# A change to a kernel

A Trainium2 kernel in raw Bass. Each change is traced through the code before it is run; then its result is given, and at the end why.

## The inputs

From the reference program:

~~~python
kernel_name = 'mk_seq_postln_d1_jaxref_r8_3e4078'
~~~

The reference program's inputs, by name, type and shape:

~~~text
L0_attn_x: float32 [4, 1024, 128]
L0_attn_Wq: float32 [128, 128]
L0_attn_bq: float32 [128]
L0_attn_Wk: float32 [128, 128]
L0_attn_bk: float32 [128]
L0_attn_Wv: float32 [128, 128]
L0_attn_bv: float32 [128]
L0_attn_Wo: float32 [128, 128]
L0_attn_bo: float32 [128]
L0_ffn_wq: float32 [128, 128]
L0_ffn_wk: float32 [128, 128]
L0_ffn_wv: float32 [128, 128]
L0_ffn_wo: float32 [128, 128]
L0_ffn_w_router: float32 [128, 8]
L0_ffn_wg: float32 [8, 128, 384]
L0_ffn_wu: float32 [8, 128, 384]
L0_ffn_wd: float32 [8, 384, 128]
L0_ffn_g1: float32 [128]
L0_ffn_g2: float32 [128]
~~~

## The kernel

This version passes the check below. Parts that the changes do not touch are left out, as marked.

~~~python
from contextlib import ExitStack
import numpy as np
import concourse.bass as bass
from concourse import mybir
F32 = mybir.dt.float32
BF16 = mybir.dt.bfloat16
I32 = mybir.dt.int32
ALU = mybir.AluOpType
ACT = mybir.ActivationFunctionType
AX = mybir.AxisListType
P = 128
B, T, D = 4, 1024, 128
NT = T // P
H, HD = 16, 8
G, J = 4, 4
HALF = 512
# ... lines 17 to 32 left out
CHUNKS = G * NT
# ... lines 34 to 42 left out
PIECES = score_pieces()
# ... lines 44 to 47 left out
E_ROPE, E_V, E_MAX = 13, 18, 25
A_JOBS = (32, 33, 34, 35, 36, 37, 38, 39, 44, 45, 46)
A_EXP, A_MAX0, A_PHI = 40, 41, 42
MAX_IN_EXPERTS = 57
A_MAX, MAX_ATT_STEPS = 2, 27
E_FINAL, F_STEPS = 30, 5
def max_plan():
    where = [("experts", n, MAX_IN_EXPERTS * (n - E_MAX + 1) / (UNITS - E_MAX)) for n in range(E_MAX, UNITS)]
    rest = G * len(PIECES) - MAX_IN_EXPERTS
    where += [("attend", n, MAX_IN_EXPERTS + rest * (n + 1 - A_MAX) / MAX_ATT_STEPS) for n in range(A_MAX, A_JOBS[0])]
    plan, done, turn = {}, 0, None
    for phase, n, target in where:
# ... lines 60 to 68 left out
        if finished:
            assert phase == "attend" and n + 3 < finished * NS
# ... lines 71 to 74 left out
def ring_plan():
    items = []
    for phase, n in [("experts", n) for n in range(UNITS)] + [("attend", n) for n in range(A_JOBS[0])]:
# ... lines 78 to 80 left out
        if phase == "attend" and n >= 2 and STEPS[(n - 2) % NS][3]:
            items.append(("out", n))
    return {item: i for i, item in enumerate(items)}
RING = ring_plan()
NR = len(RING)
BANKS = 3
def block_program(nc, x_rows, x_cols, attn_w, cols, rows, consts, consts_b, stack_rows, rope, w_router,
                  wg, wu, wd, out):
    with ExitStack() as ctx:
        def sb(name, shape, dt=F32):
            return ctx.enter_context(nc.sbuf_tensor(name, shape, dt))
        def sem(name):
            return ctx.enter_context(nc.semaphore(name))
# ... lines 94 to 98 left out
        COLS = sb("COLS", [P, 4])
# ... lines 100 to 107 left out
        PARTS = sb("PARTS", [P, 2, 3, HALF], BF16)
        TERMS = sb("TERMS", [P, 2, HALF])
        SRC = sb("SRC", [P, 2, HALF])
        REM = sb("REM", [P, 2, HALF])
        PHI_QT = sb("PHI_QT", [P, T])
# ... lines 113 to 130 left out
        SM = sb("SM", [P, 20, NT])
# ... lines 132 to 135 left out
        PS = ctx.enter_context(nc.psum_tensor("PS", [P, 8, HALF], F32))
        q_parts = nc.dram_tensor("q_parts", (H, 3, HD, T), BF16).ap()
        k_parts = nc.dram_tensor("k_parts", (H, 3, HD, T), BF16).ap()
        max_parts = nc.dram_tensor("max_parts", (3, J, T), BF16).ap()
        weights_loaded = sem("weights_loaded")
        moe_weights_loaded = sem("moe_weights_loaded")
        ones_loaded = sem("ones_loaded")
        setup_done, psum_cleared = sem("setup_done"), sem("psum_cleared")
        xt_loaded, x_loaded = sem("xt_loaded"), sem("x_loaded")
        x_used, xt_used = sem("x_used"), sem("xt_used")
        part1_done, rem_done, part2_done = sem("part1_done"), sem("rem_done"), sem("part2_done")
# ... lines 147 to 153 stand in the diff
        o_copied, o_turned, o_normed = sem("o_copied"), sem("o_turned"), sem("o_normed")
        lot_full, lot_copied, lwo_full = sem("lot_full"), sem("lot_copied"), sem("lwo_full")
        lnormed, lnt_full, lnt_copied = sem("lnormed"), sem("lnt_full"), sem("lnt_copied")
        sot_full, sot_copied, swo_full = sem("sot_full"), sem("sot_copied"), sem("swo_full")
        h_done, squares_done = sem("h_done"), sem("squares_done")
        snormed, snt_full, snt_copied = sem("snormed"), sem("snt_full"), sem("snt_copied")
        rope_full, rope_read, rope_added = sem("rope_full"), sem("rope_read"), sem("rope_added")
        v_full, v_copied = sem("v_full"), sem("v_copied")
        piece_full, ring_read = sem("piece_full"), sem("ring_read")
        negmax_ready, mparts_ready, mparts_stored = sem("negmax_ready"), sem("mparts_ready"), sem("mparts_stored")
        max_loaded = [sem(f"max_loaded_{g}") for g in range(G)]
        st_full, exp_done, p_masked, pv_done = sem("st_full"), sem("exp_done"), sem("p_masked"), sem("pv_done")
        router_full, router_read, gap_ready, gap_exp = (sem("router_full"), sem("router_read"), sem("gap_ready"),
                                                       sem("gap_exp"))
        gu_full, silu_done, hid_done, y_full, y_added = (sem("gu_full"), sem("silu_done"), sem("hid_done"),
                                                        sem("y_full"), sem("y_added"))
        out_ready, out_stored = sem("out_ready"), sem("out_stored")
        pool_waits, sp_waits = sem("pool_waits"), sem("sp_waits")
# ... lines 172 to 178 left out
        def half(n):
            return slice((n % 2) * HALF, (n % 2 + 1) * HALF)
# ... lines 181 to 193 left out
        def _(sp):
# ... lines 195 to 197 left out
            x_tiles = x_rows.rearrange("(b t p) d -> b p t d", b=B, p=P)
            x_batches = x_cols.rearrange("p (b t) -> b p t", b=B)
# ... lines 200 to 202 left out
            def store_parts(b, which):
                for n in range(4):
                    dst = q_parts if n < 2 else k_parts
                    wait_then(parts_ready, (b * 2 + which) * 4 + n + 1)
                    for i in range(3):
                        part = i if n < 2 else 2 - i
                        sp.dma_start(dst[:, part, :, half(n)],
                                     PARTS[:, n % 2, i, :]).then_inc(parts_stored[n % 2], 16)
            def load_stacks(b, which, free):
                for slot in range(2):
                    wait_then(parts_stored[slot], 48 * ((b * 2 + which) * 2 + 3))
# ... lines 214 to 226 left out
            def load_max(b, g):
# ... lines 228 to 232 left out
                src = max_parts.rearrange("i (j o) t -> o i j t", o=2)
                for o in range(2):
                    sp.dma_start(QS[64 * o + ROWS:64 * o + ROWS + 3, 2 * g:2 * g + 2, :],
                                 src[o]).then_inc(max_loaded[g], 16)
# ... lines 237 to 242 left out
            def softmax_inputs(b):
                store_parts(b, 1)
                load_stacks(b, 1, lambda g: (lpv_done, (b + 1) * CHUNKS))
                load_max(b, 0)
            def attend(b):
                for g in range(1, G):
                    load_max(b, g)
            def batch(b, more):
                attend(b)
# ... lines 252 to 263 left out
            sp.dma_start(COLS[:, :], cols).then_inc(weights_loaded, 16)
# ... lines 265 to 271 left out
            sp.dma_start(KS[ROWS:ROWS + 3, 0:H:2, :], stack_rows[1]).then_inc(ones_loaded, 16)
            sp.dma_start(KS[64 + ROWS:64 + ROWS + 3, 1:H:2, :], stack_rows[1]).then_inc(ones_loaded, 16)
# ... lines 274 to 281 left out
            with sp.Fori(0, B - 2) as b:
                batch(b, True)
            batch(B - 2, False)
            attend(B - 1)
            store(B - 1)
            sp.wait_ge(out_stored, 16 * B + 16)
        @block.tensor
        def _(pe):
            def project(b, r, first):
                bank = 5 + r % 2
                if r < 4:
                    if r == 0:
                        pe.wait_ge(xt_loaded, 16 * (b + 1))
# ... lines 295 to 306 stand in the diff
                        last = nc.tensor.matmul(PS[:, bank, m * 256:m * 256 + 256], XT[:, tile(2 * (r - 4) + m)],
                                                W[:, W_KL:W_KL + 2 * D], start=True, stop=True)
                    last.then_inc(nat_full, 1)
                else:
                    if r == 8:
                        pe.wait_ge(kv_inputs, b + 1)
                        pe.sem_inc(xt_used, 1)
                    if r == 10:
                        pe.wait_ge(kv_added, b * 3 + 1)
                    tiles = range(3 * (r - 8), min(3 * (r - 8) + 3, NT - 1))
                    for m, t in enumerate(tiles):
                        last = nc.tensor.matmul(PS[:, bank, m * 144:m * 144 + 144], PHI_K[:, t, :],
                                                VL[:, t, :, :], start=True, stop=True)
                    last.then_inc(kv_full, 1)
            def linear_scores(b, n):
# ... lines 322 to 324 left out
                if n >= 3:
                    pe.wait_ge(ls_copied, b * CHUNKS + n - 2)
# ... lines 327 to 330 left out
            def linear_outputs(b, n, first):
                g, c = n // NT, n % NT
                u = n // 4
                cols = slice((c % 4) * P, (c % 4 + 1) * P)
                pe.wait_ge(ls_masked, b * CHUNKS + n + 1)
                if c % 4 == 0:
                    if u >= 2:
                        pe.wait_ge(o_copied, b * 16 + u - 1)
                    elif u == 0 and not first:
                        pe.wait_ge(o_copied, b * 16)
                for j in range(J):
                    last = nc.tensor.matmul(PS[32 * j:32 * j + HD + 1, 4 + u % 2, cols], VL[:, c, 4 * g + j, :],
                                            WORK[:, n % 4, tile(j)], start=True, stop=(c == 0),
                                            tile_position=(0, 32 * j))
                if c:
                    for j in range(J):
                        last = nc.tensor.matmul(PS[32 * j:32 * j + HD + 1, 4 + u % 2, cols],
                                                STATE[:, c, 4 * g + j, :], PHI_QT[:, tile(c)],
                                                start=False, stop=True, tile_position=(0, 32 * j))
                last.then_inc(lpv_done, 1)
            def turn_outputs(b, u, item=None):
# ... lines 352 to 354 left out
                bank = 7 if item is None else ring_bank(b, item)
                for t in range(4):
                    last = nc.tensor.transpose(PS[:, bank, tile(t)], OCOPY[:, u % 2, tile(t)], eye)
                last.then_inc(o_turned, 1)
            def turn_rows(src, banks, full):
                for t in range(NT):
                    last = nc.tensor.transpose(PS[:, banks[t // 4], tile(t % 4)], src[:, t, :], eye)
                    if t % 4 == 3:
                        last.then_inc(full, 1)
            def rows_times(src, w, banks, full):
                for t in range(NT):
                    last = nc.tensor.matmul(PS[:, banks[t // 4], tile(t % 4)], src[:, tile(t)], w,
# ... lines 367 to 392 left out
            def max_pieces(b, pieces):
                for g, i in pieces:
# ... lines 395 to 399 left out
                    bank = ring_bank(b, ("piece", g, i))
                    for m, j in enumerate(heads):
                        last = nc.tensor.matmul(PS[:, bank, m * n:(m + 1) * n], QS[:, 2 * g + j // 2, tile(qt)],
                                                KS[:, 4 * g + j, k0:k0 + n], start=True, stop=not causal)
                        if causal:
                            last = nc.tensor.matmul(PS[:, bank, (m + 1) * n - P:(m + 1) * n], eye_b, bias_b,
                                                    start=False, stop=True)
                    last.then_inc(piece_full, 1)
            def turn_max(b, g):
# ... lines 409 to 411 left out
                bank = ring_bank(b, ("max", g))
                nc.tensor.transpose(PS[0:J * NT, bank, 0:P], NMAX[:, :], eye).then_inc(piece_full, 1)
            def prepare(b, n, first):
                if n == E_TURN:
                    turn_outputs(b, 7)
                if n == E_OT:
                    pe.wait_ge(o_normed, b * 16 + 9)
                    if not first:
                        pe.wait_ge(router_read, b)
                    turn_rows(ONORM, (5, 6), lot_full)
                if n == E_WO:
                    pe.wait_ge(lot_copied, b * 2 + 2)
                    rows_times(XAT, W[:, W_OL:W_OL + D], (5, 6), lwo_full)
                if n == E_NT:
                    pe.wait_ge(lnormed, b + 1)
                    turn_rows(NRM, (5, 6), lnt_full)
                if E_ROPE <= n < E_ROPE + 4:
                    m = n - E_ROPE
                    if m == 0:
                        pe.wait_ge(lnt_copied, b * 2 + 2)
                    else:
                        pe.wait_ge(rope_read, b * 4 + m)
                    w, wr = (W_Q, W_QR) if m < 2 else (W_K, W_KR)
                    nc.tensor.matmul(PS[:, 5, :], W[:, w:w + D], XAT[:, half(m)], start=True, stop=True)
                    nc.tensor.matmul(PS[:, 6, :], W[:, wr:wr + D], XAT[:, half(m)],
                                     start=True, stop=True).then_inc(rope_full, 1)
                if n == E_V:
                    pe.wait_ge(rope_read, b * 4 + 4)
                    rows_times(XAT, W[:, W_V:W_V + D], (5, 6), v_full)
                turn, pieces, _ = PLAN.get(("experts", n), NOTHING)
                turn_max(b, turn)
                max_pieces(b, pieces)
# ... lines 444 to 453 left out
            def values(b, at):
                g, (qb, kt, first, final) = at // NS, STEPS[at % NS]
# ... lines 456 to 459 left out
                if first:
# ... lines 461 to 464 left out
                for j in range(J):
                    last = nc.tensor.matmul(PS[32 * j:32 * j + HD + 1, 4, q0:HALF], VS[:, kt, 4 * g + j, :],
                                            probs[:, at % 2, j, 0:n], start=first, stop=final,
                                            tile_position=(0, 32 * j))
                last.then_inc(pv_done, 1)
            def attend(b, beside):
                for at in range(ATT):
                    if at % NS == 0:
                        pe.wait_ge(max_loaded[at // NS], 32 * (b + 1))
                    turn, pieces, _ = PLAN.get(("attend", at), NOTHING)
                    scores(b, at, 0)
                    early = 0 if turn is not None else len(pieces) // 2
                    late = len(pieces) if turn is None else 0
                    max_pieces(b, pieces[:early])
                    scores(b, at, 1)
                    max_pieces(b, pieces[early:late])
                    if at:
                        values(b, at - 1)
                    turn_max(b, turn)
                    max_pieces(b, pieces[late:])
                    if finished_half(at - 2) is not None:
                        turn_outputs(b, finished_half(at - 2), ("out", at) if ("out", at) in RING else None)
                    if beside and at in A_JOBS:
                        project(b + 1, A_JOBS.index(at), False)
                values(b, ATT - 1)
            def gate_up(b, n):
# ... lines 491 to 493 left out
                bank = 2 * (n % 2)
                nc.tensor.matmul(PS[:, bank, :], WG[:, e, tile(ht)], XNT[:, half(tb)], start=True, stop=True)
                nc.tensor.matmul(PS[:, bank + 1, :], WU[:, e, tile(ht)], XNT[:, half(tb)],
# ... lines 497 to 501 left out
                    for ht in range(HT):
                        last = nc.tensor.matmul(PS[:, 4, tile(t)], hidden[:, m % 2, ht, tile(t)],
                                                WD[:, (m % E) * HT + ht, :], start=(ht == 0), stop=(ht == HT - 1))
                last.then_inc(y_full, 1)
            def linear(b, soft):
# ... lines 507 to 518 stand in the diff
                    gate_up(b, n)
                    if n % HT == 1 and n > HT:
                        down(b, n // HT - 1)
                    if beside:
                        prepare(b + 1, n, False)
                down(b, 2 * E - 1)
            pe.wait_ge(psum_cleared, 1)
            pe.wait_ge(weights_loaded, 16 * 7)
            for r in range(len(A_JOBS)):
                project(0, r, True)
            linear(0, False)
            for n in range(UNITS):
                prepare(0, n, True)
            pe.wait_ge(moe_weights_loaded, 48)
            with pe.Fori(0, B - 1) as b:
                attend(b, True)
                linear(b + 1, True)
                experts(b, True)
            attend(B - 1, False)
            for n in (L_TURN, L_OT, L_WO, L_NT, L_ROUTER):
                soft_output(B - 1, n)
# ... lines 540 to 568 stand in the diff
            def copy_outputs(u, bank):
                nc.scalar.copy(OCOPY[:, u % 2, :], PS[:, bank, :]).then_inc(o_copied, 1)
            def copy_turned(b, dst, banks, full, done, scale=None):
                for n in range(2):
                    act.wait_ge(full, b * 2 + n + 1)
                    if scale is None:
                        nc.scalar.copy(dst[:, half(n)], PS[:, banks[n], :]).then_inc(done, 1)
                    else:
                        nc.scalar.activation(dst[:, half(n)], PS[:, banks[n], :], ACT.Copy,
                                             scale=scale).then_inc(done, 1)
            def soft_output(b, n):
# ... lines 580 to 584 left out
                if n == L_NT:
                    copy_turned(b, XNT, (3, 6), snt_full, snt_copied, COLS[:, 3:4])
                if n == L_GAP:
                    act.wait_ge(gap_ready, b + 1)
                    nc.scalar.activation(SM[:, 5, :], SM[:, 4, :], ACT.Exp).then_inc(gap_exp, 1)
            def linear(b, soft):
                for n in range(CHUNKS):
                    act.wait_ge(ls_full, b * CHUNKS + n + 1)
# ... lines 593 to 616 stand in the diff
                        last = nc.scalar.copy(VS[:, 4 * m:4 * m + 4, :, 0:HD],
                                              PS[:, 5 + m, :].rearrange("p (t h e) -> p t h e", t=4, h=H))
                    last.then_inc(v_copied, 1)
            def attend(b, beside):
                for at in range(ATT):
                    _, n = queries_of(at)
                    for pair in range(2):
                        act.wait_ge(st_full, b * 2 * ATT + 2 * at + pair + 1)
                        if at >= 2 and pair == 0:
                            act.wait_ge(pv_done, b * G * NS + at - 1)
                        nc.scalar.activation(probs[:, at % 2, 2 * pair:2 * pair + 2, 0:n],
                                             PS[:, 2 * pair:2 * pair + 2, 0:n], ACT.Exp,
                                             scale=SCALE).then_inc(exp_done, 1)
                    if finished_half(at - 1) is not None:
                        act.wait_ge(pv_done, b * G * NS + at)
                        copy_outputs(finished_half(at - 1), 4)
                    if beside and at in A_JOBS:
                        project(b + 1, A_JOBS.index(at))
                    if beside and at == A_EXP:
                        natural_exp(b + 1)
                act.wait_ge(pv_done, b * G * NS + ATT)
                copy_outputs(15, 4)
            def experts(b, beside):
                for n in range(UNITS):
                    act.wait_ge(gu_full, b * UNITS + n + 1)
                    if n >= 2:
# ... lines 643 to 656 stand in the diff
                experts(b, True)
            attend(B - 1, False)
            for n in (L_OT, L_SQ, L_NT, L_GAP):
                soft_output(B - 1, n)
            experts(B - 1, False)
        @block.gpsimd
        def _(pool):
# ... lines 664 to 685 stand in the diff
            def linear(b):
                for n in range(CHUNKS):
                    wait_then(ls_copied, b * CHUNKS + n + 1)
                    causal(WORK[:, n % 4, :].rearrange("p (j q) -> p j q", j=J), J, ls_masked)
            def prepare(b):
# ... lines 691 to 726 stand in the diff
                nc.vector.tensor_scalar(y.bitcast(I32), v.bitcast(I32), -0.5, float(0x5F3759DF), ALU.mult, ALU.add)
                dve.drain()
            def newton(y, v, t):
                nc.vector.tensor_tensor(t, y, y, ALU.mult)
                dve.drain()
                nc.vector.scalar_tensor_tensor(t, t, -0.5, v, ALU.mult, ALU.mult)
                dve.drain()
                nc.vector.scalar_tensor_tensor(y, t, 1.5, y, ALU.add, ALU.mult)
                dve.drain()
            def wide(v, n):
                return v.rearrange("p (t o) -> p t o", o=1).to_broadcast([P, NT, n])
            def four(t, n):
# ... lines 739 to 751 stand in the diff
                        t = 2 * (r - 4) + m
                        src = PS[:, bank, m * 256:m * 256 + 256]
                        nc.vector.tensor_tensor(PHI_K[:, t, :], src[:, 0:D], ROWSB[:, 0:D], ALU.add)
                        nc.vector.tensor_tensor(VL[:, t, :, 0:HD], src[:, D:2 * D].rearrange("p (h e) -> p h e", h=H),
                                                ROWSB[:, D:2 * D].rearrange("p (h e) -> p h e", h=H), ALU.add)
                    dve.drain().then_inc(nat_added, 1)
                else:
                    dve.wait_ge(kv_full, b * 3 + r - 7)
                    for m, t in enumerate(range(3 * (r - 8), min(3 * (r - 8) + 3, NT - 1))):
                        src = PS[:, bank, m * 144:m * 144 + 144].rearrange("p (h e) -> p h e", h=H)
                        nc.vector.tensor_tensor(STATE[:, t + 1, :, :], src, head_mask.to_broadcast([P, H, HD + 1]),
                                                ALU.mult)
                        dve.drain()
                        if t:
                            nc.vector.tensor_tensor(STATE[:, t + 1, :, :], STATE[:, t + 1, :, :], STATE[:, t, :, :],
                                                    ALU.add)
                            dve.drain()
# ... lines 769 to 774 stand in the diff
                dve.drain()
            def natural_phi():
                nc.vector.scalar_tensor_tensor(PHI_K[:, :, :], NRM[:, :, :], 1.0, PHI_K[:, :, :], ALU.min, ALU.add)
                dve.drain().then_inc(kv_inputs, 1)
            def norm_outputs(b, u, eps, item=None):
                g, qb = u % 8 // 2, u % 2
                bank = 7 if item is None else 5 + RING[item] % BANKS
                src = PS[:, bank, :].rearrange("p (t j c) -> p t j c", t=4, j=J)
                den = SM[:, 6:8, :].rearrange("p a b -> p (a b)").rearrange("p (t j o) -> p t j o", t=4, o=1)
                dve.wait_ge(o_turned, b * 16 + u + 1)
                if eps:
                    nc.vector.tensor_scalar(den, src[:, :, :, HD:HD + 1], eps, None, ALU.add)
                    dve.drain()
                    nc.vector.reciprocal(den, den)
                else:
                    nc.vector.reciprocal(den, src[:, :, :, HD:HD + 1])
                dve.drain()
                nc.vector.tensor_tensor(
                    ONORM[:, 4 * qb:4 * qb + 4, g * 32:g * 32 + 32].rearrange("p t (j e) -> p t j e", j=J),
                    src[:, :, :, 0:HD], den.to_broadcast([P, 4, J, HD]), ALU.mult)
# ... lines 795 to 797 left out
            def layer_stats(src, tiles):
                for t in tiles:
                    nc.vector.bn_stats(BN[:, t, :], src[:, t, :])
                dve.drain()
            def layer_variance(var, tiles):
                for t in tiles:
                    nc.vector.bn_aggr(MV[:, t, :], BN[:, t, :])
                dve.drain()
                nc.vector.tensor_scalar(var, MV[:, tiles[0]:tiles[-1] + 1, 1], LN_EPS, None, ALU.add)
                dve.drain()
            def layer_apply(dst, src, rstd, tiles):
                for t in tiles:
# ... lines 810 to 816 stand in the diff
                if n == E_WO:
                    dve.wait_ge(x_loaded, 16 * (b + 1))
                    for m in range(2):
                        dve.wait_ge(lwo_full, b * 2 + m + 1)
                        nc.vector.tensor_tensor(four(X1, m), rows_of(5 + m), four(X, m), ALU.add)
                    dve.drain().then_inc(x_used, 1)
                if n == E_BIAS:
                    nc.vector.tensor_tensor(X1[:, :, :], X1[:, :, :],
                                            ROWSB[:, 2 * D:3 * D].rearrange("p (o d) -> p o d", o=1).to_broadcast([P, NT, D]),
                                            ALU.add)
# ... lines 827 to 837 left out
                if n == E_MS:
# ... lines 839 to 842 left out
                    nc.vector.tensor_scalar(ms, ms, RMS_EPS, None, ALU.add)
# ... lines 844 to 847 left out
                    newton(rms, ms, tmp)
                    newton(rms, ms, tmp)
                if n == E_X1:
                    layer_apply(X1, X1, rstd, range(NT))
                if n == E_NRM:
                    nc.vector.tensor_tensor(NRM[:, :, :], X1[:, :, :], wide(rms, D), ALU.mult).then_inc(lnormed, 1)
# ... lines 854 to 864 stand in the diff
                    idx = turned * NPC + NPC - 1
                    src = PS[0:J * NT, 5 + RING["max", turned] % BANKS, 0:P]
                    dve.wait_ge(piece_full, b * G * NPC + idx + 1)
                    nc.vector.tensor_copy(MPARTS[:, 0, :], src)
                    dve.drain()
                    nc.vector.tensor_tensor(MREM[:, :], src, MPARTS[:, 0, :], ALU.subtract)
# ... lines 871 to 873 left out
                    nc.vector.tensor_tensor(MPARTS[:, 2, :], MREM[:, :], MPARTS[:, 1, :], ALU.subtract)
                    dve.drain().then_inc(mparts_ready, 1)
                for g, i in pieces:
# ... lines 877 to 879 left out
                    bank = 5 + RING["piece", g, i] % BANKS
                    src = PS[:, bank, 0:n * len(heads)].rearrange("p (m k) -> p m k", k=n)
                    nc.vector.tensor_reduce(MXP[:, slot, heads[0]:heads[0] + len(heads), qt], src,
# ... lines 883 to 890 left out
            def attend(b, beside):
                for at in range(ATT):
                    maxima(b, *PLAN.get(("attend", at), NOTHING))
                    if finished_half(at - 2) is not None:
                        norm_outputs(b, finished_half(at - 2), 0.0, ("out", at) if ("out", at) in RING else None)
                    if beside:
                        if at in A_JOBS:
                            project(b + 1, A_JOBS.index(at))
                        if at == A_MAX0:
                            natural_relu(b + 1)
                        if at == A_PHI:
                            natural_phi()
            def soft_output(b, n):
                ms, rms, tmp = SM[:, 0, :], SM[:, 1, :], SM[:, 2, :]
                lg, eq, one, two = (LG[:, i, :, :] for i in range(4))
                top, second = SM[:, 8, :], SM[:, 9, :]
# ... lines 907 to 919 left out
                if n == L_WO:
                    for m, bank in enumerate((3, 6)):
                        dve.wait_ge(swo_full, b * 2 + m + 1)
                        nc.vector.tensor_tensor(four(HROWS, m), rows_of(bank), four(X1, m), ALU.add)
                    dve.drain().then_inc(h_done, 1)
                if n == L_SUM:
                    nc.vector.tensor_tensor(SUM[:, :, :], HROWS[:, :, :], X1[:, :, :], ALU.add)
                if n == L_RMS:
                    dve.wait_ge(squares_done, b + 1)
                    nc.vector.tensor_reduce(ms, NRM[:, :, :], AX.X, ALU.add)
                    dve.drain()
                    nc.vector.tensor_scalar(ms, ms, 1.0 / D, RMS_EPS, ALU.mult, ALU.add)
# ... lines 932 to 944 left out
                if n == L_ROUTE2:
                    nc.vector.scalar_tensor_tensor(LG[:, 4, :, :], one, LOWEST, lg, ALU.mult, ALU.add)
                    dve.drain()
                    pick(LG[:, 4, :, :], second, two)
                    nc.vector.tensor_tensor(SM[:, 4, :], second, top, ALU.subtract)
                    dve.drain().then_inc(gap_ready, 1)
                if n == L_WEIGHTS:
                    dve.wait_ge(gap_exp, b + 1)
                    nc.vector.tensor_scalar(SM[:, 11, :], SM[:, 5, :], 1.0, None, ALU.add)
# ... lines 954 to 956 left out
                    nc.vector.tensor_tensor(SM[:, 13, :], SM[:, 12, :], SM[:, 5, :], ALU.mult)
                    dve.drain()
                    nc.vector.tensor_tensor(one, one, wide(SM[:, 12, :], E), ALU.mult)
                    nc.vector.tensor_tensor(two, two, wide(SM[:, 13, :], E), ALU.mult)
                    dve.drain()
                    nc.vector.tensor_tensor(CW[:, :, :], one, two, ALU.add)
# ... lines 963 to 969 stand in the diff
            def experts(b, beside):
                def add_expert(m):
                    tb, e = m // E, m % E
                    dve.wait_ge(y_full, b * 2 * E + m + 1)
                    for t in range(4):
                        tt = 4 * tb + t
                        nc.vector.scalar_tensor_tensor(SUM[:, tt, :], PS[:, 4, tile(t)], CW[:, tt, e:e + 1],
                                                       SUM[:, tt, :], ALU.mult, ALU.add)
                    dve.drain().then_inc(y_added, 1)
                def last_norm(b, half, step):
                    tiles = range(4 * half, 4 * half + 4)
                    var, rstd, tmp = (SM[:, i, 4 * half:4 * half + 4] for i in (1, 2, 3))
# ... lines 982 to 991 left out
                    if step == 4:
                        if half == 0:
                            dve.wait_ge(out_stored, 16 * (b + 1))
                        layer_apply(OUTB, SUM, SM[:, 2, :], tiles)
                        if half == 1:
                            dve.drain().then_inc(out_ready, 1)
                for n in range(UNITS):
                    dve.wait_ge(silu_done, b * UNITS + n + 1)
                    nc.vector.tensor_tensor(hidden[:, n // HT % 2, n % HT, :], WORK[:, 6 + n % 2, :],
                                            PS[:, 2 * (n % 2) + 1, :], ALU.mult).then_inc(hid_done, 1)
                    if n % HT == 1 and n > HT:
                        add_expert(n // HT - 1)
# ... lines 1004 to 1014 stand in the diff
            nc.vector.memset(VS[:, :, :, :], 1.0)
            nc.vector.memset(MXP[:, :, :, :], LOWEST)
            dve.drain()
            dve.sem_inc(o_normed, 1)
            dve.sem_inc(parts_stored[0], 48)
            dve.sem_inc(parts_stored[1], 48)
            dve.sem_inc(y_added, 2 * E)
            dve.sem_inc(out_stored, 16)
            dve.wait_ge(weights_loaded, 16 * 7)
            for r in range(8):
                project(0, r)
            natural_relu(0)
            natural_phi()
            for r in range(8, len(A_JOBS)):
# ... lines 1029 to 1035 stand in the diff
                experts(b, True)
            attend(B - 1, False)
            for n in (L_TURN, L_WO, L_SUM, L_RMS, L_RSB, L_NRM, L_ROUTE, L_ROUTE2, L_WEIGHTS):
                soft_output(B - 1, n)
            experts(B - 1, False)
def rope_tables():
# ... lines 1042 to 1047 left out
def kernel(**inputs):
# ... lines 1049 to 1053 left out
    x = a["L0_attn_x"].reshape(B * T, D)
# ... lines 1055 to 1083 left out
    out = nc.dram_tensor("out", (B, T, D), F32, kind="ExternalOutput").ap()
# ... lines 1085 to 1087 left out
~~~

## The check

Each version is built for the chip and then run in the instruction-level simulator with its race detector on. The run must end, and the outputs must be finite and agree with the reference within bounds. A version can fail by a data race, a semaphore race, a deadlock, NaN or inf, wrong values, a read of memory that it has not written, or a refusal by the build. The simulator fills memory that was never written with NaN and refuses most reads of bytes that still belong to an earlier tile. The race detector takes semaphore waits and drains, with what follows from them, as order. Queue order serves between TensorE's matmuls and transposes, except in the row-tile case below; on another engine it does not order a compute instruction's write after an earlier compute instruction's read, whatever the distance. It also counts as data races, when nothing orders them, two engines on one PSUM bank and 32-partition quadrant, reads included; two matmuls from different row tiles of one tiling mode into one bank and quadrant; and two Pool instructions in which different Q7 cores both read or both write the same 16 partitions, the cores being counted from each operand's start partition. A wait on an engine's compute instruction covers its earlier compute instructions. Most reads of SBUF or PSUM bytes last written under another tensor's name are refused, padding included.

## Change 1, to the kernel above

~~~diff
--- before.py
+++ after.py
@@ -147,7 +147,8 @@
         parts_ready = sem("parts_ready")
         parts_stored = [sem("parts_stored_0"), sem("parts_stored_1")]
         stack_loaded = [sem(f"stack_loaded_{g}") for g in range(G)]
-        proj_full, phi_terms, phi_done = sem("proj_full"), sem("phi_terms"), sem("phi_done")
+        proj_full, phi_exp, proj_read, phi_done = (sem("proj_full"), sem("phi_exp"), sem("proj_read"),
+                                                     sem("phi_done"))
         nat_full, nat_added, nat_exp, kv_inputs = sem("nat_full"), sem("nat_added"), sem("nat_exp"), sem("kv_inputs")
         kv_full, kv_added, state_done = sem("kv_full"), sem("kv_added"), sem("state_done")
         ls_full, ls_copied, ls_masked, lpv_done = sem("ls_full"), sem("ls_copied"), sem("ls_masked"), sem("lpv_done")
@@ -295,12 +296,12 @@
                         if not first:
                             pe.wait_ge(ring_read, b * NR)
                     if r >= 2:
-                        pe.wait_ge(phi_terms, b * 4 + r - 1)
+                        pe.wait_ge(proj_read, b * 4 + r - 1)
                     w = W[:, W_QL:W_QL + D] if r < 2 else W[:, W_KL:W_KL + D]
                     nc.tensor.matmul(PS[:, bank, :], w, XT[:, half(r)], start=True, stop=True).then_inc(proj_full, 1)
                 elif r < 8:
                     if r < 6:
-                        pe.wait_ge(phi_terms, b * 4 + r - 1)
+                        pe.wait_ge(proj_read, b * 4 + r - 1)
                     else:
                         pe.wait_ge(nat_added, b * 4 + r - 5)
                     for m in range(2):
@@ -507,12 +508,13 @@
                 pe.wait_ge(state_done, b + 1)
                 for n in range(CHUNKS):
                     linear_scores(b, n)
-                    if n:
-                        linear_outputs(b, n - 1, not soft)
-                    if n % 4 == 2 and n > 4:
+                    if n >= 2:
+                        linear_outputs(b, n - 2, not soft)
+                    if n % 4 == 3 and n > 4:
                         turn_outputs(b, n // 4 - 1)
                     if soft:
                         soft_output(b - 1, n)
+                linear_outputs(b, CHUNKS - 2, not soft)
                 linear_outputs(b, CHUNKS - 1, not soft)
             def experts(b, beside):
                 for n in range(UNITS):
@@ -540,29 +542,22 @@
             experts(B - 1, False)
         @block.scalar
         def _(act):
-            def part(b, which, n, second, src):
-                job = (b * 2 + which) * 4 + n
+            def part(b, n, second):
+                job = (b - 1) * 4 + n
                 if second:
                     act.wait_ge(rem_done, job + 1)
                     nc.scalar.copy(PARTS[:, n % 2, 1, :], REM[:, n % 2, :]).then_inc(part2_done, 1)
                 else:
-                    act.wait_ge(parts_stored[n % 2], 48 * ((b * 2 + which) * 2 + n // 2 + 1))
-                    nc.scalar.copy(PARTS[:, n % 2, 0, :], src).then_inc(part1_done, 1)
-            def split_source(n):
-                return PHI_QT[:, half(n)] if n < 2 else SRC[:, n % 2, :]
+                    act.wait_ge(rope_added, job + 1)
+                    act.wait_ge(parts_stored[n % 2], 48 * ((b * 2 + 1) * 2 + n // 2 + 1))
+                    nc.scalar.copy(PARTS[:, n % 2, 0, :], SRC[:, n % 2, :]).then_inc(part1_done, 1)
             def project(b, r):
                 if r < 4:
-                    bias = COLS[:, r // 2:r // 2 + 1]
                     act.wait_ge(proj_full, b * 4 + r + 1)
-                    if r:
-                        act.wait_ge(phi_done, b * 4 + r)
-                    nc.scalar.activation(TERMS[:, 0, :], PS[:, 5 + r % 2, :], ACT.Exp, bias=bias)
-                    nc.scalar.activation(TERMS[:, 1, :], PS[:, 5 + r % 2, :], ACT.Relu, bias=bias).then_inc(phi_terms, 1)
-                if 1 <= r < 5:
-                    act.wait_ge(phi_done, b * 4 + r)
-                    part(b, 0, r - 1, False, split_source(r - 1))
-                if 2 <= r < 6:
-                    part(b, 0, r - 2, True, None)
+                    if r >= 2:
+                        act.wait_ge(phi_done, b * 4 + r - 1)
+                    nc.scalar.activation(TERMS[:, r % 2, :], PS[:, 5 + r % 2, :], ACT.Exp,
+                                         bias=COLS[:, r // 2:r // 2 + 1]).then_inc(phi_exp, 1)
             def natural_exp(b):
                 act.wait_ge(nat_added, b * 4 + 4)
                 nc.scalar.activation(NRM[:, :, :], PHI_K[:, :, :], ACT.Exp).then_inc(nat_exp, 1)
@@ -593,24 +588,22 @@
                     if n >= 4:
                         act.wait_ge(lpv_done, b * CHUNKS + n - 3)
                     nc.scalar.copy(WORK[:, n % 4, :], PS[:, n % 3, :]).then_inc(ls_copied, 1)
-                    if n % 4 == 0 and n:
-                        act.wait_ge(lpv_done, b * CHUNKS + n)
+                    if n % 4 == 1 and n > 4:
+                        act.wait_ge(lpv_done, b * CHUNKS + n - 1)
                         copy_outputs(n // 4 - 1, 4 + (n // 4 - 1) % 2)
                     if soft:
                         soft_output(b - 1, n)
                 act.wait_ge(lpv_done, b * CHUNKS + CHUNKS)
                 copy_outputs(7, 5)
-            def prepare(b, n):
+            def prepare(b, n, first):
                 if n == E_OT:
                     copy_turned(b, XAT, (5, 6), lot_full, lot_copied)
                 if n == E_NT:
                     copy_turned(b, XAT, (5, 6), lnt_full, lnt_copied, COLS[:, 2:3])
-                if E_ROPE < n <= E_ROPE + 4:
-                    m = n - E_ROPE - 1
-                    act.wait_ge(rope_added, b * 4 + m + 1)
-                    part(b, 1, m, False, SRC[:, m % 2, :])
-                if E_ROPE + 1 < n <= E_ROPE + 5:
-                    part(b, 1, n - E_ROPE - 2, True, None)
+                if E_ROPE < n <= E_ROPE + 4 and not first:
+                    part(b, n - E_ROPE - 1, False)
+                if E_ROPE + 1 < n <= E_ROPE + 5 and not first:
+                    part(b, n - E_ROPE - 2, True)
                 if n == E_V:
                     act.wait_ge(v_full, b * 2 + 2)
                     for m in range(2):
@@ -643,14 +636,14 @@
                         act.wait_ge(hid_done, b * UNITS + n - 1)
                     nc.scalar.activation(WORK[:, 6 + n % 2, :], PS[:, 2 * (n % 2), :], ACT.Silu).then_inc(silu_done, 1)
                     if beside:
-                        prepare(b + 1, n)
+                        prepare(b + 1, n, False)
             act.wait_ge(weights_loaded, 16 * 7)
-            for r in range(8):
+            for r in range(4):
                 project(0, r)
             natural_exp(0)
             linear(0, False)
             for n in range(UNITS):
-                prepare(0, n)
+                prepare(0, n, True)
             with act.Fori(0, B - 1) as b:
                 attend(b, True)
                 linear(b + 1, True)
@@ -664,22 +657,16 @@
             def wait_then(signal, value):
                 pool.wait_ge(signal, value)
                 pool.sem_inc(pool_waits, 1)
-            def rest(b, which, n, second, src):
-                job = (b * 2 + which) * 4 + n
+            def rest(b, n, second):
+                job = (b - 1) * 4 + n
                 if second:
                     pool.wait_ge(part2_done, job + 1)
                     nc.gpsimd.tensor_tensor(PARTS[:, n % 2, 2, :], REM[:, n % 2, :], PARTS[:, n % 2, 1, :],
                                             ALU.subtract).then_inc(parts_ready, 1)
                 else:
                     pool.wait_ge(part1_done, job + 1)
-                    nc.gpsimd.tensor_tensor(REM[:, n % 2, :], src, PARTS[:, n % 2, 0, :],
+                    nc.gpsimd.tensor_tensor(REM[:, n % 2, :], SRC[:, n % 2, :], PARTS[:, n % 2, 0, :],
                                             ALU.subtract).then_inc(rem_done, 1)
-            def project(b, r):
-                if 1 <= r < 5:
-                    n = r - 1
-                    rest(b, 0, n, False, PHI_QT[:, half(n)] if n < 2 else SRC[:, n % 2, :])
-                if 2 <= r < 6:
-                    rest(b, 0, r - 2, True, None)
             def causal(v, heads, done):
                 pool.affine_select(out=v, in_=v, compare_op=ALU.is_ge, fill=0.0, base=0,
                                    pattern=[[0, heads], [1, P]], channel_multiplier=-1).then_inc(done, 1)
@@ -691,36 +678,30 @@
                 for n in range(6):
                     if n < 4:
                         if n >= 2:
-                            pool.wait_ge(rem_done, (b * 2 + 1) * 4 + n - 1)
+                            pool.wait_ge(rem_done, (b - 1) * 4 + n - 1)
                         pool.wait_ge(rope_read, b * 4 + n + 1)
                         nc.gpsimd.tensor_tensor(SRC[:, n % 2, :], TERMS[:, 0, :], TERMS[:, 1, :],
                                                 ALU.add).then_inc(rope_added, 1)
                     if 1 <= n < 5:
-                        rest(b, 1, n - 1, False, SRC[:, (n - 1) % 2, :])
+                        rest(b, n - 1, False)
                     if n >= 2:
-                        rest(b, 1, n - 2, True, None)
-            def attend(b, beside):
+                        rest(b, n - 2, True)
+            def attend(b):
                 for at in range(ATT):
                     qb, kt, _, _ = STEPS[at % NS]
                     if kt >= 4 * qb:
                         for pair in range(2):
                             wait_then(exp_done, b * 2 * ATT + 2 * at + pair + 1)
                             causal(probs[:, at % 2, 2 * pair:2 * pair + 2, 0:P], 2, p_masked)
-                    if beside and at in A_JOBS:
-                        project(b + 1, A_JOBS.index(at))
             pool.memset(QS[:, :, :], 0.0)
             pool.memset(KS[:, :, :], 0.0)
             pool.drain().then_inc(setup_done, 1)
-            pool.wait_ge(ones_loaded, 32)
-            for r in range(8):
-                project(0, r)
             linear(0)
-            prepare(0)
             with pool.Fori(0, B - 1) as b:
-                attend(b, True)
+                attend(b)
                 linear(b + 1)
                 prepare(b + 1)
-            attend(B - 1, False)
+            attend(B - 1)
         @block.vector
         def _(dve):
             def seed(y, v):
@@ -739,13 +720,27 @@
                 return t[:, 4 * n:4 * n + 4, :]
             def rows_of(bank):
                 return PS[:, bank, :].rearrange("p (t d) -> p t d", d=D)
+            def split(b, which, n):
+                src = PHI_QT[:, half(n)] if which == 0 and n < 2 else SRC[:, n % 2, :]
+                parts, rem = PARTS[:, n % 2], REM[:, n % 2, :]
+                dve.wait_ge(parts_stored[n % 2], 48 * ((b * 2 + which) * 2 + n // 2 + 1))
+                nc.vector.tensor_copy(parts[:, 0, :], src)
+                dve.drain()
+                nc.vector.tensor_tensor(rem, src, parts[:, 0, :], ALU.subtract)
+                dve.drain()
+                nc.vector.tensor_copy(parts[:, 1, :], rem)
+                dve.drain()
+                nc.vector.tensor_tensor(parts[:, 2, :], rem, parts[:, 1, :], ALU.subtract)
+                dve.drain().then_inc(parts_ready, 1)
             def project(b, r):
                 bank = 5 + r % 2
                 if r < 4:
                     phi = PHI_QT[:, half(r)] if r < 2 else SRC[:, r % 2, :]
-                    dve.wait_ge(phi_terms, b * 4 + r + 1)
-                    nc.vector.scalar_tensor_tensor(phi, TERMS[:, 0, :], 1.0, TERMS[:, 1, :], ALU.min,
-                                                   ALU.add).then_inc(phi_done, 1)
+                    dve.wait_ge(phi_exp, b * 4 + r + 1)
+                    nc.vector.tensor_scalar(phi, PS[:, bank, :], COLS[:, r // 2:r // 2 + 1], 0.0, ALU.add, ALU.max)
+                    dve.drain().then_inc(proj_read, 1)
+                    nc.vector.scalar_tensor_tensor(phi, TERMS[:, r % 2, :], 1.0, phi, ALU.min, ALU.add)
+                    dve.drain().then_inc(phi_done, 1)
                 elif r < 8:
                     dve.wait_ge(nat_full, b * 4 + r - 3)
                     for m in range(2):
@@ -769,6 +764,8 @@
                     dve.drain().then_inc(kv_added, 1)
                     if r == 10:
                         dve.sem_inc(state_done, 1)
+                if 1 <= r < 5:
+                    split(b, 0, r - 1)
             def natural_relu(b):
                 dve.wait_ge(nat_exp, b + 1)
                 nc.vector.tensor_scalar(PHI_K[:, :, :], PHI_K[:, :, :], 0.0, None, ALU.max)
@@ -810,7 +807,7 @@
                     nc.vector.tensor_scalar(dst[:, t, :], src[:, t, :], MV[:, t, 0:1], rstd[:, t:t + 1],
                                             ALU.subtract, ALU.mult)
                 dve.drain()
-            def prepare(b, n):
+            def prepare(b, n, first):
                 var, rstd, tmp, ms, rms = (SM[:, i, :] for i in range(14, 19))
                 if n == E_TURN:
                     norm_outputs(b, 7, LIN_EPS)
@@ -854,11 +851,16 @@
                 if E_ROPE <= n < E_ROPE + 4:
                     m = n - E_ROPE
                     dve.wait_ge(rope_full, b * 4 + m + 1)
-                    if m:
-                        dve.wait_ge(rope_added, b * 4 + m)
+                    if m and not first:
+                        dve.wait_ge(rope_added, (b - 1) * 4 + m)
                     nc.vector.tensor_tensor(TERMS[:, 0, :], PS[:, 5, :], ROPE[:, 0, half(m)], ALU.mult)
                     nc.vector.tensor_tensor(TERMS[:, 1, :], PS[:, 6, :], ROPE[:, 1, half(m)],
                                             ALU.mult).then_inc(rope_read, 1)
+                    if first:
+                        dve.drain()
+                        nc.vector.tensor_tensor(SRC[:, m % 2, :], TERMS[:, 0, :], TERMS[:, 1, :], ALU.add)
+                        dve.drain()
+                        split(b, 1, m)
                 maxima(b, *PLAN.get(("experts", n), NOTHING))
             def maxima(b, turned, pieces, finished):
                 if turned is not None:
@@ -963,7 +965,7 @@
                     dve.drain()
             def linear(b, soft):
                 for n in range(CHUNKS):
-                    if n % 4 == 2 and n > 4:
+                    if n % 4 == 3 and n > 4:
                         norm_outputs(b, n // 4 - 1, LIN_EPS)
                     if soft:
                         soft_output(b - 1, n)
@@ -1004,11 +1006,11 @@
                     if E_FINAL <= n < E_FINAL + F_STEPS:
                         last_norm(b, 0, n - E_FINAL)
                     if beside:
-                        prepare(b + 1, n)
+                        prepare(b + 1, n, False)
                 add_expert(2 * E - 1)
                 for step in range(F_STEPS):
                     last_norm(b, 1, step)
-            for bank in range(8):
+            for bank in (5, 4):
                 nc.vector.memset(PS[:, bank, :], 0.0)
             dve.drain().then_inc(psum_cleared, 1)
             nc.vector.memset(VL[:, :, :, :], 1.0)
@@ -1029,7 +1031,7 @@
                 project(0, r)
             linear(0, False)
             for n in range(UNITS):
-                prepare(0, n)
+                prepare(0, n, True)
             with dve.Fori(0, B - 1) as b:
                 attend(b, True)
                 linear(b + 1, True)
~~~

### Trace

1. The hunks, in order.
 - Semaphores: `phi_terms` is replaced by `phi_exp` and `proj_read`.
 - PE `project`: waits `proj_read`, banks 5/6.
 - PE `linear`: outputs lag by two chunks and turns move to `n % 4 == 3` (banks 4, 5, 7; WORK, OCOPY).
 - ACT `part`: job is `(b - 1) * 4 + n`, only for the rope split at b>=1. `project` is one Exp into `TERMS[r % 2]`.
 - ACT `linear`: copies move to `n % 4 == 1`. `prepare` takes `first`; the startup range becomes 4.
 - Pool: `rest` renumbered, `project` removed, startup loses `pool.wait_ge(ones_loaded, 32)`, `project(0, r)` and `prepare(0)`.
 - DVE: new `split`, `project` computes the relu and phi, `prepare` does batch 0's rope sum and split, `norm_outputs` moves to `n % 4 == 3`, memset covers banks 5 and 4 only.

2. Projection handshake. ACT Exp waits `proj_full`. DVE waits `phi_exp`, reads `PS[:, bank, :]`, drains, increments `proj_read`. Thus the two PSUM reads are serial. PE r=2 waits `b*4+1`, so the bank 5 read of r=0 is done; r=4 waits `b*4+3` and r=5 waits `b*4+4`, matching banks 5 and 6. ACT at r=2 waits `phi_done` `b*4+1`, so `TERMS[0]` is free. The `tensor_scalar` takes one [P,1] fp32 pointer and one immediate, with a PSUM source and SBUF output, which VectorE may do. Closed by `dve.drain().then_inc(proj_read, 1)`.

3. Does `split` reuse PARTS or REM too early? For b=1, which=0, n=0 the wait is 48*5 on slot 0: the initial 48 plus four stores. Those stores follow Pool's `parts_ready`, so Pool's REM reads are done too. Within a job n=2 waits 48*6, the store of n=0, which SP issues once `parts_ready` reaches that job. Every step inside `split` is separated by a drain. Closed.

4. TERMS and SRC between DVE and Pool. At b=1 DVE at m waits `rope_added` `(b-1)*4+m` = m, and Pool's counts begin at b=1, so they match. SRC: Pool n=2 waits `rem_done` 1, and that REM operation itself waited ACT's `part1_done`, so both readers of `SRC[0]` are finished. The next `project` SRC write comes after `phi_exp`, issued by ACT after it waited `rem_done` for all four jobs. At b=0 DVE does the sum itself behind drains. TERMS at m=0 is preceded by the phi reads on DVE, drained. Closed.

5. `parts_ready` now has two incrementing engines. Can DVE's n=0 for the next batch overtake Pool's n=3? DVE reaches it at at=32/33, behind `phi_exp`, behind ACT's `st_full`, behind PE scores on stacks whose load waits both `parts_stored` slots. In the other direction, Pool's first rope sum waits `rope_read`, which DVE raises after its drained splits. Both directions are ordered.

6. Linear lag. n=0: scores only; n=2: outputs 0; n=5: outputs 3, so `lpv_done` is 4. ACT at n=5 waits `n - 1` = 4 and copies u=0 from bank 4. PE outputs 8 (u=2, bank 4) come at n=10 and wait `o_copied` 1. Turn 0 at n=7 and DVE norm at n=7 agree. Last trips: ACT n=29 waits 28 and copies u=6, PE n=31 turns u=6, the tail emits outputs 30 and 31, ACT waits 32 and copies u=7. WORK: ACT n waits `n-3`, outputs through n-4, reached by PE at n-2, which needs no later copy. OCOPY slot 0 at n=13 follows `lpv_done` 12, issued by PE after turn 0. No cycle and no early overwrite.

7. Memset of banks 5 and 4 only. Which reads touch PSUM that no matmul writes? `copy_outputs` reads all 128 partitions while the outputs write 9 rows of each 32; its printed banks are `4 + (n // 4 - 1) % 2`, 5 and 4. In bank 7, and in banks 0-3 and 6, the reads cover only rows and columns that transposes or matmuls write. Closed by `for bank in (5, 4)`.

8. The removed startup wait. SP writes the ones rows: `sp.dma_start(KS[ROWS:ROWS + 3, 0:H:2, :], stack_rows[1]).then_inc(ones_loaded, 16)` and the second one at `64 + ROWS`. Total 32. Who waits for 32 now? Before, Pool did, ahead of `project(0, r)`: its `rest` raised `rem_done` and `parts_ready`, on which SP stored the parts, then loaded the stacks, then PE waited `stack_loaded`. That chain carried the ones' completion to PE.

9. Is there a substitute? Batch 0's `parts_ready` is now raised by DVE in `split`. DVE's startup waits are `weights_loaded` 16*7 and per-job semaphores. ACT startup waits `weights_loaded`. PE startup waits `psum_cleared`, `weights_loaded`, later `moe_weights_loaded`. Pool goes from `setup_done` straight to `linear(0)`. None of these, and no added line in the diff, names `ones_loaded`. Some SP lines (274 to 281) and the `linear_scores` and `max_pieces` preambles are left out, so a wait there cannot be excluded.

10. Who reads the rows? `max_pieces` multiplies `QS[:, ...]` by `KS[:, 4 * g + j, k0:k0 + n]`, all 128 partitions, hence rows ROWS..ROWS+2 and 64+ROWS.. of KS. Could the later stack DMAs on SP's queue order it? The Trainium skill's DMA page states that two DMAs on the same queue or engine are not ordered, and that only the full completion semaphore shows the data landed. `stack_loaded` counts other DMAs. In practice the ones would land long before, so values would likely be right, but no printed wait names that DMA's semaphore ahead of the PE read.

11. Weighing. The handshakes, the lag and the PSUM clear close. The remaining fault is the dropped `pool.wait_ge(ones_loaded, 32)`, which leaves the ones DMA into KS with no printed wait on its semaphore. It does not depend on schedule for the detector. The forecast is a data race, with the reserve that an unprinted wait could cover it.

Verdict before the run: it fails with a data race (chance of passing: 23 in 100).

### Result

The version failed with a semaphore race.

~~~text
SemaphoreRace: The program ends on core 0 but no engine of the core is ordered after these semaphore increments. Wait for each on core 0 before the program ends (a plain Pool drain also waits for Pool's own DMAs):
  semaphore $102 ones_loaded: SP (I-62) (incremented it to 16), SP (I-63) (incremented it to 32)
~~~

## Trying a fix

Steps 8 and 9 name the lost wait. The message's semaphore $102 `ones_loaded` reaches 16 at SP I-62 and 32 at SP I-63, the two KS row loads. A PE wait for 32 before `linear(0, False)` restores the end-of-program order, and it also comes before the stack reads.

~~~diff
--- before.py
+++ after.py
@@ -529,4 +529,5 @@
             for r in range(len(A_JOBS)):
                 project(0, r, True)
+            pe.wait_ge(ones_loaded, 32)
             linear(0, False)
             for n in range(UNITS):
~~~

PE now waits for the full 32 of the two DMAs before any matmul on the KS stacks, and both increments are ordered before the end. The DMAs precede the part stores on SP and should need only the setup, so a cycle is unlikely. The run reached the end check, which lists no other semaphore. A wrong value hidden behind this message is the remaining risk. Chance of passing: 91 in 100.

The patched version passed the check.

The run confirms that this one wait closes the fault; the patched version was not run on a chip. The patch cures the fault: PE holds `linear(0, False)` until both row loads have landed, and the change stays whole. A wait on Pool before its `linear(0)` would reach `max_pieces` through `ls_masked`, but would come after the first `linear_scores`, whose operands are not printed. The forecast's "should need only the setup" guesses at left-out SP lines.

## Why change 1 failed

The deciding rule comes from the message: each semaphore increment by a DMA must have an engine of its core ordered after it when the program ends. Before the change, Pool's startup wait supplied that order, and its later `rem_done` and `parts_ready` carried the order of the rows on toward their reader.

Whether a chip could read stale rows is not shown: the message names no pair on KS, and the later stack loads and PE's waits on them, which might order the rows, are left out.

The trace in hindsight. Steps 8 and 9 found the removed line and that nothing printed replaces it. Step 11 went wrong in turning this into a forecast of "a data race". It followed only the DMA's bytes into KS and did not ask what becomes of a semaphore that has lost its only printed waiter. The check already lists a semaphore race beside a data race, and the message reports the increments and no pair on KS.

Step 7's conclusion on the memset of banks 5 and 4 holds, since the patched version passes with it, though some matmuls into banks 0 to 3 are not printed.

Step 3 is wrong that for b=1, which=0 the earlier stores "follow Pool's `parts_ready`": batch 0's jobs are all split on DVE, behind drains, and Pool first raises `parts_ready` in `prepare(1)`. Its reason holds from b=2 on, and its conclusion stands.

Step 8's account of how Pool's wait reached PE agrees with the printed lines, except that the stack loads, SP's calls for batch 0 and PE's wait on `stack_loaded` are not printed.

To carry over. When a change removes waits, list the semaphores they waited on; a DMA's increment that no engine of its core is ordered after when the program ends is reported as a semaphore race, whether or not its data is ordered.
